# A change to a kernel

A Trainium2 kernel in raw Bass. Each change is traced through the code before it is run; then its result is given, and at the end why.

## The inputs

From the reference program:

~~~python
kernel_name = 'mk_gnn_preln_d2_gnn_r8_703ef8'
~~~

The reference program's inputs, by name, type and shape:

~~~text
x: float32 [6250, 256]
src: int32 [106250]
dst: int32 [106250]
edge_weight: float32 [106250]
L0_gnn_ln6_g: float32 [256]
L0_gnn_ln6_b: float32 [256]
L0_gnn_W6: float32 [256, 256]
L0_gnn_b6: float32 [256]
L0_gnn_ln7_g: float32 [256]
L0_gnn_ln7_b: float32 [256]
L0_gnn_W7: float32 [256, 256]
L0_gnn_b7: float32 [256]
L0_gnn_Wp: float32 [256, 256]
L0_gnn_bp: float32 [256]
L1_gnn_gat_W: float32 [256, 256]
L1_gnn_att_src: float32 [4, 64]
L1_gnn_att_dst: float32 [4, 64]
L1_gnn_gat_bias: float32 [256]
L1_gnn_prelu1_a: float32 [256]
L1_gnn_Wq: float32 [256, 256]
L1_gnn_bq: float32 [256]
L1_gnn_Wk: float32 [256, 256]
L1_gnn_bk: float32 [256]
L1_gnn_Wv: float32 [256, 256]
L1_gnn_bv: float32 [256]
L1_gnn_Wskip: float32 [256, 256]
L1_gnn_bskip: float32 [256]
L1_gnn_prelu2_a: float32 [256]
~~~

## The kernel

This version passes the check below. Parts that the changes do not touch are left out, as marked.

~~~python
from contextlib import ExitStack
import concourse.bass as bass
from concourse import mybir
F32 = mybir.dt.float32
I32 = mybir.dt.int32
I16 = mybir.dt.int16
ALU = mybir.AluOpType
ACT = mybir.ActivationFunctionType
P = 128
N = 6250
E = 106250
D = 256
H = 4
# ... lines 14 to 19 left out
NP = NT * P
NW = NP + P
ROW = 260
RW = D + 1
AGW = 264
# ... lines 25 to 51 left out
    both = eng.value_load(m.ctw[0:1, bass.ds(g * TW + TW - 1, 1)]) & TABLE_BITS
# ... lines 53 to 64 left out
def hold(m, eng):
    eng.sem_inc(m.held[str(eng.engine)], 1)
# ... lines 67 to 73 left out
def prepare(nc, m, a):
    TB = 4
    NTB = NGW // TB
    A = 8
# ... lines 78 to 82 left out
    with ExitStack() as c:
# ... lines 84 to 86 left out
        psW = c.enter_context(nc.psum_tensor("in_psW", [TB * A, 2, 512], F32))
# ... lines 88 to 122 left out
        rows = lambda t_: t_[0:NP, :].rearrange("(t p) n -> p t n", p=P)
# ... lines 124 to 129 left out
        def _(pool):
# ... lines 131 to 134 left out
            nc.gpsimd.memset(m.ident[:], 0.0).then_inc(s_set, 1)
            pool.wait_ge(s_set, 1)
            nc.gpsimd.affine_select(out=m.ident[:], in_=m.ident[:], compare_op=ALU.not_equal, fill=1.0,
# ... lines 138 to 150 left out
        def _(sp):
# ... lines 152 to 157 left out
            for k, n in enumerate(m.ROWS):
                sp.dma_start(m.rows[:, k, :], a[n].partition_broadcast(P)).then_inc(s_w, 16)
# ... lines 160 to 166 left out
            with nc.allow_non_contiguous_dma(reason="the blocks of a group's own rows and columns"):
# ... lines 168 to 187 left out
            for j in range(NLB):
# ... lines 189 to 192 left out
                sp.dma_start(rows(m.t1)[:, batch(j), :], h[:, batch(j), :]).then_inc(s_st, 16)
# ... lines 194 to 197 left out
        def _(dve):
# ... lines 199 to 213 left out
            y.chain(nc.vector.scalar_tensor_tensor(loF[:], hiF[:], -float(B), m.relW[:, 0:NC], ALU.mult, ALU.add))
            dve.wait_ge(s_set, 1)
            for t in range(NTB):
# ... lines 217 to 224 left out
                nc.vector.tensor_tensor(hi[:, t % 2], hi[:, t % 2], each(m.wF[:, 0:NC], A), ALU.mult).then_inc(s_hi, 1)
# ... lines 226 to 247 left out
            y.chain(nc.vector.scalar_tensor_tensor(cw[:, :, 5], xbw[:], 64.0, nww[:], ALU.mult, ALU.add))
            nc.vector.tensor_scalar(m.steps[:], m.iota[:, 0:NT], float(P), None, ALU.mult)
            nc.vector.memset(m.rcolW[:, NGW:NGW + 1], 0.0)
# ... lines 251 to 287 left out
            def factors(j, part_, s_sd, s_nm):
                dve.wait_ge(s_sd, j + 1)
                y.chain(nc.vector.reciprocal(r[:, part_], sd[:, part_]))
                nc.vector.scalar_tensor_tensor(nm[:, part_], mv[:, part_, :, 0], -1.0, r[:, part_], ALU.mult, ALU.mult).then_inc(s_nm, 1)
# ... lines 292 to 295 left out
            def affine(j):
                dve.wait_ge(s_nrm2, j + 1)
                y.chain(nc.vector.tensor_tensor(h[:, batch(j), :], h[:, batch(j), :],
                                                m.row("g6").unsqueeze(1).broadcast_to([P, LB, D]), ALU.mult))
# ... lines 300 to 322 left out
            nc.vector.tensor_tensor(disT[:], disT[:], posT[:], ALU.mult).then_inc(s_dis, 1)
# ... lines 324 to 327 left out
            for j in range(NLB):
                if j not in ON_ACT:
                    nc.vector.tensor_tensor(h[:, batch(j), :], h[:, batch(j), :],
                                            dis[:, batch(j)].unsqueeze(2).broadcast_to([P, LB, D]), ALU.mult).then_inc(s_scd, 1)
# ... lines 332 to 338 left out
            y.chain(nc.vector.tensor_scalar(m.mk01[:, :, 0, 1:UW], lastE[:, :, 0:UW - 1], -BIG, None, ALU.mult))
            y.chain(nc.vector.tensor_scalar(m.mk01[:, :, 1, 1:UW], lastE[:, :, 0:UW - 1][:, :, ::-1], -BIG, None, ALU.mult))
            for j, e in ((0, 0), (1, UW - 1)):
                y.chain(nc.vector.tensor_tensor(m.mkFL[:, :, j, :], rel, rel[:, :, e:e + 1].broadcast_to([P, NGW, UW]), ALU.not_equal))
            y.chain(nc.vector.tensor_scalar(m.mkFL[:], m.mkFL[:], -BIG, None, ALU.mult))
# ... lines 344 to 348 left out
            y.chain(nc.vector.tensor_tensor(mks[:, 0, 0:P], con[:], sgl[:], ALU.mult))
            y.chain(nc.vector.tensor_tensor(mks[:, 1, 0:P], nex[:], sgl[:], ALU.mult))
            y.chain(nc.vector.tensor_copy(mks[:, 2, 0:P], con[:]))
            nc.vector.tensor_scalar(mks[:], mks[:], -1.0, BIG, ALU.add, ALU.mult).then_inc(s_seg, 1)
            dve.wait_ge(s_rel2, 1)
            nc.vector.tensor_scalar(m.rcolW[:, 0:NGW], pt[:, 2, 0:NGW], m.iotap[:, 0:1], None, ALU.is_equal).then_inc(s_seg, 1)
# ... lines 355 to 361 left out
            for k in range(2):
                nc.vector.tensor_scalar(m.wqk[:, k, :], pt[:, 2 + k, 0:D + 1], float(D) ** -0.5, None, ALU.mult)
            dve.wait_ge(s_pw, 3)
            y.chain(nc.vector.tensor_scalar(m.bqk[:], pt[0:1, 1, 0:D + 1], float(D) ** -0.5, None, ALU.mult))
        @block.tensor
        def _(pe):
# ... lines 368 to 370 left out
            for t in range(NTB):
                pe.wait_ge(s_lo, t + 1)
                pe.wait_ge(s_hi, t + 1)
                to = psW[:, t // 8, t % 8 * TB * B:(t % 8 + 1) * TB * B]
# ... lines 375 to 381 left out
            for c_ in range(NCH):
                n_ = min(P, NC - c_ * P)
                to = psX[0:n_, c_ * P:c_ * P + P] if c_ < 4 else psD[0:n_, (c_ - 3) * P:(c_ - 2) * P]
                last = nc.tensor.transpose(to, m.relW[:, c_ * P:c_ * P + n_], m.ident[:])
# ... lines 386 to 412 left out
            nc.tensor.transpose(psD[:, 0:NT], disT[:], m.ident[0:NT, 0:NT]).then_inc(s_dT, 1)
# ... lines 414 to 423 left out
        def _(act):
            for j in range(NLB):
                act.dma_start(h[:, batch(j), :], rows(a["x"])[:, batch(j), :]).then_inc(s_x[j], 16)
            for k, (n0, n1) in enumerate(((0, 8), (8, NTB))):
                act.wait_ge(s_mm, n1)
                nc.scalar.activation(sums[:, n0:n1].rearrange("p t g b -> p (t g b)"),
                                     psW[:, k, 0:(n1 - n0) * TB * B], ACT.Copy).then_inc(s_sums, 1)
# ... lines 431 to 439 left out
            def first_half(j):
                normalise(j, 0, ACT.Relu, s_nm1, s_nrm1)
                act.wait_ge(s_nrm1, j + 1)
                act.dma_start(rows(m.h0)[:, batch(j), 0:D], h[:, batch(j), :]).then_inc(s_h0[j], 16)
# ... lines 444 to 463 left out
            with nc.allow_non_contiguous_dma(reason="a column of the records"):
                act.dma_start(rows(m.h0)[:, :, D], dis[:]).then_inc(s_col, 16)
# ... lines 466 to 471 left out
def gcn_layer(nc, m, tag, layer):
# ... lines 473 to 478 left out
    with ExitStack() as c:
        sb = lambda n, s, d=F32: c.enter_context(nc.sbuf_tensor(tag + n, s, d))
        sem = semaphores(nc, c, tag)
        psb = lambda n: c.enter_context(nc.psum_tensor(tag + n, [P, 512], F32))
        G = sb("G", [P, NBW, UW, D])
        oh, scol = sb("oh", [P, UW, P]), sb("scol", [P, 1])
# ... lines 485 to 494 left out
        (s_zero, s_oh, s_ohu, s_scol, s_agg, s_ev, s_done, s_own, s_add, s_chain, s_turn, s_lt, s_prod,
         s_hid, s_turn2, s_lt2, s_prod2, s_var, s_dev, s_rd, s_nrm, s_turn3, s_lt3, s_prod3, s_res, s_st) = (sem(n) for n in (
             "zero", "oh", "ohu", "scol", "agg", "ev", "done", "own", "add", "chain", "turn", "lt", "prod",
# ... lines 498 to 548 left out
        def _(dve):
            y = Tally(dve, s_chain)
            def spread(k, w, q):
                dve.wait_ge(s_ohu, w * UW + (q + 1) * QW)
                hold(m, dve)
                for u in range(q * QW, q * QW + QW):
                    nc.vector.tensor_scalar(oh[:, u, :], m.iota[:], relx[:, u:u + 1], wx[:, u:u + 1],
                                            ALU.is_equal, ALU.mult).then_inc(s_oh, 1)
            def node(n, between):
                dve.wait_ge(s_own, n * LD + LD)
                dve.wait_ge(s_ev, n + 1)
# ... lines 560 to 567 left out
                y.chain(nc.vector.scalar_tensor_tensor(o1, psO[:, 0:D], dis, bias, ALU.mult, ALU.add))
# ... lines 569 to 581 left out
                if layer == 1:
# ... lines 583 to 585 left out
                    y.chain(nc.vector.tensor_tensor(rd[:], rd[:], dis, ALU.mult))
                    y.chain(nc.vector.tensor_scalar(nb[:], src, mv[:, 0:1], rd[:, 0:1], ALU.subtract, ALU.mult))
                    y.chain(nc.vector.tensor_tensor(nb[:], nb[:], m.row("g7"), ALU.mult))
                    nc.vector.scalar_tensor_tensor(o2[:], m.row("c7"), dis, nb[:], ALU.mult, ALU.add).then_inc(s_res, 1)
# ... lines 590 to 596 left out
            with dve.Fori(0, NGW) as k:
                nwin, past = load_pack(nc, m, dve, k)
                base = past + k
                with dve.Fori(0, nwin) as i:
# ... lines 601 to 607 left out
                    def between():
                        nc.vector.tensor_tensor(scol[:], m.rcolW[:, bass.ds(k, 1)], m.first[:, bass.ds(i, 1)],
                                                ALU.mult).then_inc(s_scol, 1)
# ... lines 611 to 617 left out
        def _(pe):
            def turn(n, src, ready, done):
                pe.wait_ge(ready, n + 1)
                hold(m, pe)
                nc.tensor.transpose(psT[:, 0:P], src[:, 0:P], m.ident[:])
                nc.tensor.transpose(psT[:, P:2 * P], src[:, P:2 * P], m.ident[:]).then_inc(done, 1)
# ... lines 624 to 645 left out
            with pe.Fori(0, NGW // NBW) as t:
                for b in range(NBW):
                    nwin, past = load_pack(nc, m, pe, t * NBW + b)
                    base = past + (t * NBW + b)
                    with pe.Fori(0, nwin) as i:
                        w = base + i
                        for u in range(UW):
                            for j in between.get(u, ()):
                                step(w, j)
                            if u == 0:
                                pe.wait_ge(s_ev, w + 1)
                                hold(m, pe)
                            if u == UW - 1:
                                pe.wait_ge(s_scol, w + 1)
                                nc.tensor.matmul(ps[0:1, 0:D], scol[:], stage[:], start=False, stop=False)
                            if u % QW == 0:
                                pe.wait_ge(s_g[b][u // QW], t * (16 * QW) + 16 * QW)
                                pe.wait_ge(s_oh, w * UW + u + QW)
                            last = nc.tensor.matmul(ps[:, 0:D], oh[:, u, :], G[:, b, u, :], start=(u == 0), stop=(u == UW - 1))
                            if u % QW == QW - 1 and u < UW - 1:
                                last.then_inc(s_ohu, QW)
                        last.then_inc(s_ohu, QW)
                        for j in behind:
                            step(w, j)
            base, = load_wide(nc, m, pe, NGW, ("base",))
            for j in range(2 if layer == 1 else 6):
                step(base, j)
        @block.scalar
        def _(act):
            def evict(n, r, ready, done):
                act.wait_ge(ready, n + 1)
                hold(m, act)
                nc.scalar.activation(lt[:, r, :], psT[:, 0:D], ACT.Copy).then_inc(done, 1)
            def node(n):
                evict(n, 0, s_turn, s_lt)
                if layer == 2:
                    evict(n, 1, s_turn2, s_lt2)
                act.wait_ge(s_var, n + 1)
                hold(m, act)
                nc.scalar.activation(sd[:], mv[:, 1:2], ACT.Sqrt, bias=m.eps[:, 0:1]).then_inc(s_dev, 1)
                if layer == 2:
                    evict(n, 2, s_turn3, s_lt3)
            def result(n):
                act.wait_ge(s_rd, n + 1)
                act.wait_ge(s_st, n * ST + ST)
                act.wait_ge(s_prod3, n + 1)
                hold(m, act)
                nc.scalar.activation(t3[:], psG[:, 0:AGW], ACT.Copy, scale=rd[:, 0:1]).then_inc(s_res, 1)
            act.wait_ge(s_zero, 1)
            act.sem_inc(s_ev, 1)
            with act.Fori(0, NGW) as k:
                nwin, past = load_pack(nc, m, act, k)
                base = past + k
                with act.Fori(0, nwin) as i:
                    w = base + i
                    node(w)
                    act.wait_ge(s_ohu, (w + 2) * UW)
                    hold(m, act)
                    nc.scalar.activation(stage[:], ps[:, 0:D], ACT.Copy).then_inc(s_ev, 1)
                    if layer == 2:
                        result(w)
                act.sem_inc(s_done, 1)
            base, = load_wide(nc, m, act, NGW, ("base",))
            node(base)
            if layer == 2:
                result(base)
def gat_layer(nc, m):
    tag = "g3_"
    LD, ST, NQ = 16, 48, UW // QW
    GL = UW * 16
    SW = HC + 1
    with ExitStack() as c:
        sb = lambda n, s, d=F32: c.enter_context(nc.sbuf_tensor(tag + n, s, d))
        sem = semaphores(nc, c, tag)
        psb = lambda n, s: c.enter_context(nc.psum_tensor(tag + n, s, F32))
        G, Gp = sb("G", [P, NBW, UW, AGW]), sb("Gp", [P, 2, UW, AGW])
        oh, ohT = sb("oh", [P, 2, UW, P]), sb("ohT", [P, UW, P])
        relx, relz, scol, stage = sb("relx", [P, UW]), sb("relz", [P, UW]), sb("scol", [P, H]), sb("stage", [P, AGW])
        win, winx, mkr = sb("win", [P, 2, H]), sb("winx", [P, H]), sb("mkr", [H, 2, 3 * (P + 1)])
        relb = sb("relb", [P, 2, UW * P], I16)
        L, F, W, M, W2 = (sb(n, [P, H, UW]) for n in ("L", "F", "W", "M", "W2"))
        T, z, mkx = sb("T", [P, 2, H, UW]), sb("z", [P, H, UW + 1]), sb("mkx", [P, 2, H, UW])
        run, In, Lb, Out = sb("run", [H, P + 1]), sb("In", [H, P]), sb("Lb", [H, P + 1]), sb("Out", [H, P])
        pf, rec, e = sb("pf", [1, H]), sb("rec", [P, AGW]), sb("e", [P, 2, H])
        v, v2, t4, lt, q_ = sb("v", [P, D]), sb("v2", [P, D]), sb("t4r", [P, RW]), sb("lt", [P, 2, P]), sb("q", [P, RW])
        skip = sb("skip", [P, D])
        mx, ls, m2, ab, sm, rs = (sb(n, [P, H]) for n in ("mx", "ls", "m2", "ab", "sm", "rs"))
        psA, psP, ps, psN, psO, psR = (psb("psA", [P, 512]), psb("psP", [P, 512]), psb("ps", [P, 512]), psb("psN", [P, 512]),
# ... lines 734 to 740 stand in the diff
        s_win = [sem(f"win{b}") for b in range(2)]
        s_rb = [sem(f"rb{b}") for b in range(2)]
        (s_zero, s_relx, s_oh, s_hT, s_pa, s_aq, s_pw, s_agx, s_ev, s_scol, s_pf, s_mkx, s_L, s_F, s_s1, s_rt, s_run, s_Lb, s_In,
         s_s2, s_cpy, s_bt, s_edge, s_W2, s_M, s_z, s_exp, s_lastM, s_gp, s_xch, s_xoh, s_xpa, s_xpu, s_xwin, s_own,
         s_node, s_ex, s_exn, s_e, s_used, s_red, s_x1, s_turn, s_lt, s_prod, s_res, s_st) = (sem(n) for n in (
             "zero", "relx", "oh", "hT", "pa", "aq", "pw", "agx", "ev", "scol", "pf", "mkx", "L", "F", "s1", "rt", "run", "Lb", "In",
             "s2", "cpy", "bt", "edge", "W2", "M", "z", "exp", "lastM", "gp", "xch", "xoh", "xpa", "xpu", "xwin", "own",
             "node", "ex", "exn", "e", "used", "red", "x1", "turn", "lt", "prod", "res", "st"))
        block = c.enter_context(nc.Block())
        heads = lambda t_: t_.rearrange("p u (h c) -> p u h c", h=H)
        uh = lambda t_: t_.rearrange("p h u -> p u h")
        flat = lambda t_: t_.rearrange("p h u -> p (h u)")
        cols = lambda t_, k: t_[:, bass.ds(k * UW, UW)]
        KN = 9
        def passes(eng, body):
            body(0, 0, 0, 0, None)
            with nc.Fori(0, (NGW - 1) // NLOOP, engines=bass.OrderedEngineSet([eng.engine]), hint_back_edge=True) as t:
                past = None
                for j in range(1, NLOOP + 1):
                    past = body(t * NLOOP + j, t * (NLOOP // NBW) + j // NBW, t * (NLOOP // 2) + j // 2, j % NBW, past)
            past = None
            for k in range((NGW - 1) // NLOOP * NLOOP + 1, NGW + 1):
                past = body(k, k // NBW, k // 2, k % NBW, past)
        def parts(k):
            if not isinstance(k, int):
                return True, True, True
            return k < NGW, k >= 1, k + 1 < NGW
        @block.gpsimd
        def _(pool):
            nc.gpsimd.memset(run[:], -BIG)
            nc.gpsimd.memset(Lb[:], -BIG)
            nc.gpsimd.memset(t4[:], 1.0)
            nc.gpsimd.memset(stage[:], 0.0).then_inc(s_zero, 1)
            for g in range(NGW):
                b = g % NBW
                if g >= NBW:
                    pool.wait_ge(s_gp, (g - NBW + 1) * NQ)
                for u in range(UW):
                    pool.indirect_dma_start(G[:, b, u, :], None, m.t3, IOA(ap=m.srcI[:, g * UW + u:g * UW + u + 1],
                                                                           axis=0)).then_inc(s_g[b], 16)
        @block.sync
        def _(sp):
            def load(start):
                sp.dma_start(rec[:], m.t3[bass.ds(start, P), :]).then_inc(s_own, 16)
            def store(n, start):
                sp.wait_ge(s_res, n + 1)
                sp.wait_ge(s_st, n * ST + ST)
                hold(m, sp)
                sp.dma_start(m.t4[bass.ds(start, P), :], t4[:]).then_inc(s_st, 16)
                sp.dma_start(m.qk[bass.ds(start, P), :], q_[:]).then_inc(s_st, 16)
                sp.dma_start(m.sk[bass.ds(start, P), :], skip[:]).then_inc(s_st, 16)
            def turn(n, start, before):
                sp.wait_ge(s_used, n + 1)
                hold(m, sp)
                load(start)
                store(n, before)
            def places(k, b):
                sp.dma_start(relb[:, b % 2, :], m.relrow[bass.ds(k * (UW * P), UW * P)].partition_broadcast(P)).then_inc(s_rb[b % 2], 16)
            def window(k, r):
                d0, = load_wide(nc, m, sp, k, ("d0",))
                sp.dma_start(win[:, r, :], m.t3[bass.ds(d0, P), ROW:AGW]).then_inc(s_win[r], 16)
            def row_masks(k, r):
                sp.dma_start(mkr[:, r, :], m.rmask[bass.ds(k * (3 * (P + 1)), 3 * (P + 1))].partition_broadcast(H)).then_inc(s_mk[r], 16)
            def body(k, kq, kh, b, past):
                logits, agg, lead = parts(k)
                if lead:
                    if agg:
                        sp.wait_ge(s_s2, k)
                        hold(m, sp)
                    row_masks(k + 1, (b + 1) % 2)
                if not isinstance(k, int) or k + 2 < NGW:
                    sp.wait_ge(s_pa, k + 1)
                    hold(m, sp)
                    window(k + 2, b % 2)
                if logits:
                    d0, = load_wide(nc, m, sp, k, ("d0",))
                    nwin, xb = load_pack(nc, m, sp, k)
# ... lines 818 to 847 left out
        def _(dve):
# ... lines 849 to 876 left out
            def node_maxima(n):
                y.at(n * KN)
                dve.wait_ge(s_own, n * LD + LD)
                dve.wait_ge(s_ev, n + 1)
# ... lines 881 to 884 left out
                y.chain(nc.vector.tensor_scalar(mx[:], sums[:, :, HC], 0.0, -BIG, ALU.is_equal, ALU.mult))
                y.k += 1
                nc.vector.scalar_tensor_tensor(ls[:], ls[:], 0.2, ls[:], ALU.mult, ALU.max).then_inc(s_node, 1)
                y.chain(nc.vector.tensor_tensor(mx[:], mx[:], stage[:, ROW:AGW], ALU.add))
                y.chain(nc.vector.tensor_tensor(m2[:], mx[:], ls[:], ALU.max))
                nc.vector.tensor_tensor(e[:, 0], mx[:], m2[:], ALU.subtract)
                nc.vector.tensor_tensor(e[:, 1], ls[:], m2[:], ALU.subtract).then_inc(s_ex, 1)
            def node_factors(n):
                y.at(n * KN + 5)
                sums = hv(stage[:, 0:ROW])
                dve.wait_ge(s_exn, n + 1)
                hold(m, dve)
                y.chain(nc.vector.tensor_tensor(ab[:], sums[:, :, HC], e[:, 0], ALU.mult))
                y.chain(nc.vector.scalar_tensor_tensor(sm[:], ab[:], 1e-16, e[:, 1], ALU.add, ALU.add))
                y.chain(nc.vector.reciprocal(rs[:], sm[:]))
                nc.vector.tensor_tensor(e[:], e[:], rs[:].unsqueeze(1).broadcast_to([P, 2, H]), ALU.mult).then_inc(s_e, 1)
            def node_rows(n):
                y.at(n * KN + 8)
                sums = hv(stage[:, 0:ROW])
                dve.wait_ge(s_e, n + 1)
                dve.wait_ge(s_used, n + 1)
                hold(m, dve)
                for h in range(H):
                    last = nc.vector.scalar_tensor_tensor(v[:, h * HC:h * HC + HC], sums[:, h, 0:HC], e[:, 0, h:h + 1],
                                                          v2[:, h * HC:h * HC + HC], ALU.mult, ALU.add)
                last.then_inc(s_red, 1)
                dve.wait_ge(s_red, n + 1)
                hold(m, dve)
                y.chain(nc.vector.tensor_tensor(v[:], v[:], m.row("gat_bias"), ALU.add))
            def node_prelu(n):
                dve.wait_ge(s_st, n * ST + ST)
                hold(m, dve)
                nc.vector.scalar_tensor_tensor(t4[:, 0:D], v[:], 0.0, m.row("prelu1"), ALU.min, ALU.mult).then_inc(s_x1, 1)
                dve.wait_ge(s_x1, n * 2 + 1)
                hold(m, dve)
                nc.vector.scalar_tensor_tensor(t4[:, 0:D], v[:], 0.0, t4[:, 0:D], ALU.max, ALU.add).then_inc(s_x1, 1)
            def node_all(n):
                node_maxima(n)
                node_factors(n)
                node_rows(n)
                node_prelu(n)
            def logits_more(k, b, nwin, xb, xb1):
                hold(m, dve)
                with dve.If(nwin > 1):
                    with dve.Fori(1, nwin) as i:
                        dve.wait_ge(s_agx, xb1 + 1)
                        hold(m, dve)
                        extra_turned(b, i, xb + xb1 + i - 1)
                        dve.wait_ge(s_xpa, xb + i + 1)
                        hold(m, dve)
                        nc.vector.tensor_tensor(uh(L[:]), uh(L[:]), psA[:, 0:H * UW].rearrange("p (u h) -> p u h", h=H),
                                                ALU.add).then_inc(s_xpu, 1)
                        dve.wait_ge(s_xpu, xb + i)
                        hold(m, dve)
            def aggregate_more(k, nwin, xb, filled, scored):
                hold(m, dve)
                with dve.If(nwin > 1):
                    with dve.Fori(1, nwin) as i:
                        dve.wait_ge(s_agx, xb + i)
                        dve.wait_ge(s_pa, scored)
                        hold(m, dve)
                        extra_hot(k, i, filled + i - 1, xb + i - 1)
                        node_all(xb + k + i)
                        hold(m, dve)
            def weigh(b, q):
                us = slice(q * QW, q * QW + QW)
                part = lambda t_: heads(t_[:, :, 0:ROW])[:, us, :, 0:HC]
                nc.vector.tensor_tensor(part(Gp[:, b % 2]), part(G[:, b]), uh(p)[:, us].unsqueeze(3).broadcast_to([P, QW, H, HC]),
                                        ALU.mult).then_inc(s_gp, 1)
            def body(k, kq, kh, b, past):
                logits, agg, lead = parts(k)
                r = b % 2
                nwin, xb = load_pack(nc, m, dve, k)
                nwin1, xb1, n1 = 1, 0, 0
                if agg:
                    nwin1, xb1 = past or load_pack(nc, m, dve, k - 1)
                    n1 = xb1 + (k - 1)
                if logits:
                    dve.wait_ge(s_g[b], kq * GL + GL)
                    dve.wait_ge(s_pa, k + 1)
# ... lines 965 to 975 stand in the diff
                    nc.vector.scalar_tensor_tensor(L[:], L[:], 0.2, L[:], ALU.mult, ALU.max).then_inc(s_L, 1)
                if lead:
                    dve.wait_ge(s_oh, k * NQ + NQ)
                    hold(m, dve)
                    nc.vector.tensor_copy(relx[:], cols(m.relW, k + 1)).then_inc(s_relx, 1)
                if logits:
                    dve.wait_ge(s_mkx, k + 1)
                    dve.wait_ge(s_L, k * 2 + 2)
                    hold(m, dve)
                    nc.vector.tensor_tensor_scan(flat(F[:]), flat(mkx[:, 0]), flat(L[:]), -BIG, ALU.add, ALU.max).then_inc(s_F, 1)
                    dve.wait_ge(s_F, k + 1)
                    hold(m, dve)
                    nc.vector.tensor_tensor_scan(flat(W[:])[:, ::-1], flat(mkx[:, 1]), flat(F[:])[:, ::-1], -BIG,
                                                 ALU.add, ALU.max).then_inc(s_s1, 1)
                if agg:
                    node_maxima(n1)
                if lead:
                    if agg:
                        dve.wait_ge(s_agx, xb1 + 1)
# ... lines 995 to 1000 stand in the diff
                    hold(m, dve)
                    nc.vector.tensor_tensor_scan(run[:, 1:P + 1], mkr[:, r, 0:128], psR[0:H, P:2 * P], run[:, 0:1],
                                                 ALU.add, ALU.max).then_inc(s_run, 1)
                    nc.vector.tensor_tensor_scan(Lb[:, 0:P][:, ::-1], mkr[:, r, 129:257][:, ::-1], psR[0:H, 0:P][:, ::-1], -BIG,
                                                 ALU.add, ALU.max).then_inc(s_Lb, 1)
                    dve.wait_ge(s_run, k + 1)
                    hold(m, dve)
                    nc.vector.tensor_tensor(In[:], run[:, 0:P], mkr[:, r, 258:386], ALU.add).then_inc(s_In, 1)
                    dve.wait_ge(s_Lb, k + 1)
                    hold(m, dve)
                    nc.vector.tensor_tensor(Out[:], Lb[:, 1:P + 1], mkr[:, r, 259:387], ALU.add).then_inc(s_s2, 1)
                    dve.wait_ge(s_In, k + 1)
                    hold(m, dve)
                    nc.vector.tensor_copy(run[:, 0:1], run[:, P:P + 1]).then_inc(s_cpy, 1)
                if agg:
                    node_factors(n1)
                if lead:
                    dve.wait_ge(s_relx, k + 2)
                    for q in range(NQ):
                        one_hot(k + 1, b + 1, q)
                if logits:
                    dve.wait_ge(s_bt, k + 1)
                    hold(m, dve)
                    edge = m.mkFL[:, bass.ds(k, 1)].rearrange("p a j u -> p (a j) u")
                    nc.vector.tensor_tensor(T[:], edge.unsqueeze(2).broadcast_to([P, 2, H, UW]),
                                            psB.unsqueeze(3).broadcast_to([P, 2, H, UW]), ALU.add).then_inc(s_edge, 1)
                    dve.wait_ge(s_edge, k + 1)
                    if agg:
                        dve.wait_ge(s_lastM, k)
                    hold(m, dve)
                    nc.vector.tensor_tensor(W2[:], T[:, 0], W[:], ALU.max).then_inc(s_W2, 1)
                    dve.wait_ge(s_W2, k + 1)
                    hold(m, dve)
                    nc.vector.tensor_tensor(M[:], W2[:], T[:, 1], ALU.max).then_inc(s_M, 1)
                    dve.wait_ge(s_M, k + 1)
                    dve.wait_ge(s_cpy, k + 1)
                    hold(m, dve)
                    nc.vector.tensor_tensor(z[:, :, 0:UW], L[:], M[:], ALU.subtract)
                    nc.vector.tensor_tensor(z[:, :, UW], psB[:, 0], M[:, :, 0], ALU.subtract).then_inc(s_z, 1)
                if agg:
                    node_rows(n1)
                    node_prelu(n1)
                    aggregate_more(k - 1, nwin1, xb1, xb + nwin - 1 + xb1, k + 2 if lead else NGW)
                if logits:
                    if not (isinstance(k, int) and k < 2):
                        dve.wait_ge(s_aq, (k - 1) * NQ)
                    if agg:
                        dve.wait_ge(s_agx, xb1 + 1)
                    hold(m, dve)
                    nc.vector.tensor_tensor(Gp[:, r, :, ROW:AGW], uh(M[:]),
                                            cols(m.lastE, k).unsqueeze(2).broadcast_to([P, UW, H]), ALU.mult).then_inc(s_lastM, 1)
                    dve.wait_ge(s_exp, k + 1)
                    hold(m, dve)
                    for q in range(NQ):
                        weigh(b, q)
                return nwin, xb
            dve.wait_ge(s_zero, 1)
            dve.sem_inc(s_agx, 1)
            nc.vector.tensor_copy(relx[:], m.relW[:, 0:UW]).then_inc(s_relx, 1)
            dve.wait_ge(s_relx, 1)
            for q in range(NQ):
                turned_hot(0, 16, q)
            for q in range(NQ):
                one_hot(0, 0, q)
            passes(dve, body)
            base, = load_wide(nc, m, dve, NGW, ("base",))
            node_all(base)
        @block.tensor
        def _(pe):
            def score(k, kh, b, q):
                if q == 0:
                    pe.wait_ge(s_win[b % 2], kh * 16 + 16)
                pe.wait_ge(s_hT, k * NQ + q + 1)
                hold(m, pe)
                for u in range(q * QW, q * QW + QW):
                    last = nc.tensor.matmul(psA[:, u * H:u * H + H], ohT[:, u, :], win[:, b % 2, :], start=True, stop=True)
                if q == NQ - 1:
                    last.then_inc(s_pa, 1)
            def node_turn(n):
                pe.wait_ge(s_x1, n * 2 + 2)
                hold(m, pe)
                for j in range(2):
                    last = nc.tensor.transpose(psN[:, j * P:j * P + P], t4[:, j * P:j * P + P], m.ident[:])
                last.then_inc(s_turn, 1)
                nc.tensor.matmul(psW[:], m.ident[:], m.rows[:, 0:2, :], start=True, stop=True)
            def node_multiply(n):
                pe.wait_ge(s_lt, n + 1)
                hold(m, pe)
                for j in range(2):
                    nc.tensor.matmul(psO[:, 0:RW], lt[:, j, :], m.wqk[:, j, :], start=(j == 0), stop=False)
                nc.tensor.matmul(psO[:, 0:RW], m.ones[0:1, :], m.bqk[:], start=False, stop=True)
                for j in range(2):
                    nc.tensor.matmul(psK[:, 0:D], lt[:, j, :], m.wsk[:, j, :], start=(j == 0), stop=False)
                nc.tensor.matmul(psK[:, 0:D], m.ones[0:1, :], m.bsk[:], start=False, stop=True).then_inc(s_prod, 1)
            def body(k, kq, kh, b, past):
                logits, agg, lead = parts(k)
                b1 = (b - 1) % 2
                nwin1, xb1, n1 = 1, 0, 0
                if agg:
                    nwin1, xb1 = past or load_pack(nc, m, pe, k - 1)
                    n1 = xb1 + (k - 1)
                def add(q):
                    if q == 0:
                        pe.wait_ge(s_ev, n1 + 1)
                        pe.wait_ge(s_pw, k)
                    pe.wait_ge(s_gp, (k - 1) * NQ + q + 1)
                    hold(m, pe)
                    for u in range(q * QW, q * QW + QW):
                        if u == UW - 1:
                            pe.wait_ge(s_scol, k)
                            for h in range(H):
                                nc.tensor.matmul(ps[0:1, h * SW:h * SW + SW], scol[:, h:h + 1], stage[:, h * SW:h * SW + SW],
                                                 start=False, stop=False)
                        last = nc.tensor.matmul(ps[:, 0:AGW], oh[:, b1, u, :], Gp[:, b1, u, :], start=(u == 0), stop=(u == UW - 1))
                    last.then_inc(s_aq, 1)
                if agg:
# ... lines 1117 to 1123 stand in the diff
                        with pe.Fori(1, nwin) as i:
                            e0 = xb + i - 1
                            pe.wait_ge(s_xoh, xb + xb1 + i)
                            hold(m, pe)
                            pe.wait_ge(s_xwin, e0 * 16 + 16)
                            hold(m, pe)
                            for u in range(UW):
                                last = nc.tensor.matmul(psA[:, u * H:u * H + H], ohT[:, u, :], winx[:], start=True, stop=True)
                            last.then_inc(s_xpa, 1)
                if agg:
                    add(0)
                if logits:
                    pe.wait_ge(s_s1, k + 1)
                    hold(m, pe)
                    nc.tensor.transpose(psR[0:H, 0:P], W[:, :, 0], m.ident[:])
                    nc.tensor.transpose(psR[0:H, P:2 * P], W[:, :, UW - 1], m.ident[:]).then_inc(s_rt, 1)
                if agg:
                    for q in range(1, NQ):
                        add(q)
                if logits:
                    pe.wait_ge(s_s2, k + 1)
                    hold(m, pe)
                    nc.tensor.transpose(psB[:, 0], In[:], m.ident[0:H, 0:H])
                    nc.tensor.transpose(psB[:, 1], Out[:], m.ident[0:H, 0:H]).then_inc(s_bt, 1)
                if lead:
# ... lines 1149 to 1155 stand in the diff
                if agg:
                    with pe.If(nwin1 > 1):
                        with pe.Fori(1, nwin1) as i:
                            pe.wait_ge(s_ev, n1 + i + 1)
                            pe.wait_ge(s_xoh, xb + nwin - 1 + xb1 + i)
                            hold(m, pe)
                            for u in range(UW):
                                last = nc.tensor.matmul(ps[:, 0:AGW], ohT[:, u, :], Gp[:, b1, u, :], start=(u == 0), stop=(u == UW - 1))
                            last.then_inc(s_agx, 1)
                            node_turn(n1 + i)
                            node_multiply(n1 + i)
                return nwin, xb
            for q in range(NQ):
                score(0, 0, 0, q)
            passes(pe, body)
            base, = load_wide(nc, m, pe, NGW, ("base",))
            node_turn(base)
            node_multiply(base)
        @block.scalar
        def _(act):
            def node_exp(n):
                act.wait_ge(s_ex, n + 1)
                hold(m, act)
                nc.scalar.activation(e[:], e[:], ACT.Exp).then_inc(s_exn, 1)
            def node_own(n):
                act.wait_ge(s_e, n + 1)
                hold(m, act)
                for h in range(H):
                    last = nc.scalar.activation(v2[:, h * HC:h * HC + HC], rec[:, h * SW:h * SW + HC], ACT.Copy, scale=e[:, 1, h:h + 1])
                last.then_inc(s_used, 1)
            def node_evict(n):
                act.wait_ge(s_turn, n + 1)
                hold(m, act)
                nc.scalar.activation(lt[:].rearrange("p j e -> p (j e)"), psN[:, 0:D], ACT.Copy).then_inc(s_lt, 1)
            def node_result(n):
                act.wait_ge(s_st, n * ST + ST)
                act.wait_ge(s_prod, n + 1)
                hold(m, act)
                nc.scalar.activation(q_[:], psO[:, 0:RW], ACT.Copy)
                nc.scalar.activation(skip[:], psK[:, 0:D], ACT.Copy).then_inc(s_res, 1)
            def finish(n):
                act.wait_ge(s_red, n + 1)
                hold(m, act)
                nc.scalar.activation(stage[:], ps[:, 0:AGW], ACT.Copy).then_inc(s_ev, 1)
            def masks(k):
                nc.scalar.activation(mkx[:], m.mk01[:, bass.ds(k, 1)].rearrange("p a j u -> p (a j) u")
                                     .unsqueeze(2).broadcast_to([P, 2, H, UW]), ACT.Copy).then_inc(s_mkx, 1)
            def body(k, kq, kh, b, past):
                logits, agg, lead = parts(k)
                nwin1, xb1, n1 = 1, 0, 0
                if agg:
                    nwin1, xb1 = past or load_pack(nc, m, act, k - 1)
                    n1 = xb1 + (k - 1)
                nwin, xb = load_pack(nc, m, act, k)
                if agg:
                    node_exp(n1)
                if lead:
                    act.wait_ge(s_s1, k + 1)
                    hold(m, act)
                    masks(k + 1)
                if agg:
                    node_own(n1)
                if logits:
                    act.wait_ge(s_z, k + 1)
                    if agg:
                        act.wait_ge(s_pf, k)
                    hold(m, act)
                    nc.scalar.activation(p, z[:, :, 0:UW], ACT.Exp)
                    nc.scalar.activation(pf[:], z[0:1, :, UW], ACT.Exp).then_inc(s_exp, 1)
                    if not (isinstance(k, int) and k < 2):
                        act.wait_ge(s_aq, (k - 1) * NQ)
                    if agg:
                        act.wait_ge(s_agx, xb1 + 1)
                    hold(m, act)
                    nc.scalar.activation(heads(Gp[:, b % 2, :, 0:ROW])[:, :, :, HC], uh(z[:, :, 0:UW]), ACT.Exp).then_inc(s_pw, 1)
                if agg:
                    act.wait_ge(s_aq, k * NQ)
                    finish(n1)
                if agg:
                    node_evict(n1)
                    node_result(n1)
                    with act.If(nwin1 > 1):
                        with act.Fori(1, nwin1) as i:
                            node_exp(n1 + i)
                            node_own(n1 + i)
                            act.wait_ge(s_agx, xb1 + i + 1)
                            hold(m, act)
                            finish(n1 + i)
                            node_evict(n1 + i)
                            node_result(n1 + i)
                return nwin, xb
            act.wait_ge(s_zero, 1)
            act.sem_inc(s_ev, 1)
# ... lines 1249 to 1255 left out
def transformer_layer(nc, m):
# ... lines 1257 to 1259 left out
    with ExitStack() as c:
        sb = lambda n, s, d=F32: c.enter_context(nc.sbuf_tensor(tag + n, s, d))
        sem = semaphores(nc, c, tag)
        psb = lambda n, s: c.enter_context(nc.psum_tensor(tag + n, s, F32))
        G = sb("G", [P, NBW, UW, RW])
        oh, ohT, ohx = sb("oh", [P, 4, UW, P]), sb("ohT", [P, UW, P]), sb("ohx", [P, UW, P])
        relx, relz, scol, stage = sb("relx", [P, 2, UW]), sb("relz", [P, UW]), sb("scol", [P, 2]), sb("stage", [P, RW])
# ... lines 1267 to 1275 left out
        psA, ps, psN, psO, psR = (psb("psA", [P, 2, 512]), psb("ps", [P, 2, 512]), psb("psN", [P, 512]),
                                   psb("psO", [P, 512]), psb("psR", [P, 512]))
        psB, psF = psR[:, 256:258], psR[:, 272:273]
# ... lines 1279 to 1282 left out
        (s_zero, s_relx, s_oh, s_hT, s_pa, s_pu, s_aq, s_ok, s_agx, s_ev, s_scol, s_pf, s_F, s_s1, s_rt, s_run, s_Lb, s_In,
         s_s2, s_cpy, s_bt, s_edge, s_W2, s_M, s_z, s_exp, s_gp, s_xch, s_xoh, s_xop, s_xpa, s_xpu, s_xwin, s_own,
         s_sum, s_x1, s_base, s_turn, s_lt, s_prod, s_out, s_res, s_st) = (sem(n) for n in (
             "zero", "relx", "oh", "hT", "pa", "pu", "aq", "ok", "agx", "ev", "scol", "pf", "F", "s1", "rt", "run", "Lb", "In",
# ... lines 1287 to 1383 left out
        def _(dve):
# ... lines 1385 to 1405 left out
            def dot(b, u, into, counter):
                nc.vector.tensor_tensor_reduce(out=junk[:, u % 2, :], in0=G[:, b, u, :], in1=psA[:, u % 2, 0:RW], scale=1.0, scalar=0.0,
                                               op0=ALU.mult, op1=ALU.add, accum_out=into[:, u:u + 1]).then_inc(counter, 1)
            def node_sum(n):
                dve.wait_ge(s_ev, n + 1)
# ... lines 1411 to 1416 left out
            def node_scale(n):
                dve.wait_ge(s_sum, n * 2 + 2)
                hold(m, dve)
                nc.vector.tensor_scalar(an[:], stage[:], rs[:, 0:1], None, ALU.mult).then_inc(s_x1, 1)
            def node_base(n):
# ... lines 1422 to 1424 left out
                nc.vector.scalar_tensor_tensor(base_[:], m.row("bv"), an[:, D:RW], skip[:], ALU.mult, ALU.add).then_inc(s_base, 1)
# ... lines 1426 to 1430 left out
            def node_halves(n):
# ... lines 1432 to 1435 left out
                nc.vector.scalar_tensor_tensor(v[:], v[:], 0.0, m.row("prelu2"), ALU.min, ALU.mult).then_inc(s_out, 1)
# ... lines 1437 to 1475 left out
            def row_forward(k, r, kh):
# ... lines 1477 to 1481 left out
                nc.vector.tensor_tensor_scan(run[:, 1:P + 1], mkr[:, r, 0:128], psR[0:1, P:2 * P], run[:, 0:1],
                                             ALU.add, ALU.max).then_inc(s_run, 1)
            def row_backward(r):
                nc.vector.tensor_tensor_scan(Lb[:, 0:P][:, ::-1], mkr[:, r, 129:257][:, ::-1], psR[0:1, 0:P][:, ::-1], -BIG,
# ... lines 1486 to 1515 left out
            def carry_column(k, r):
                dve.wait_ge(s_pf, k + 1)
                hold(m, dve)
                nc.vector.tensor_scalar(scol[:, r:r + 1], psF, m.rcolW[:, bass.ds(k, 1)], None, ALU.mult).then_inc(s_scol, 1)
# ... lines 1520 to 1609 left out
        def _(pe):
            def node_turn(n):
                pe.wait_ge(s_x1, n + 1)
                hold(m, pe)
                for j in range(2):
                    last = nc.tensor.transpose(psN[:, j * P:j * P + P], an[:, j * P:j * P + P], m.ident[:])
# ... lines 1616 to 1622 left out
            def body(k, kq, kh, b, past):
# ... lines 1624 to 1636 left out
                def add(u):
                    if u % QW == 0:
                        pe.wait_ge(s_gp, (k - 2) * NQ + u // QW + 1)
                    if u == UW - 1:
                        pe.wait_ge(s_ev, n2 + 1)
                        hold(m, pe)
                        pe.wait_ge(s_scol, k - 1)
                        nc.tensor.matmul(ps[0:1, r, 0:RW], scol[:, b % 2:b % 2 + 1], stage[:], start=False, stop=False)
# ... lines 1645 to 1647 left out
                def row_turn():
                    pe.wait_ge(s_s1, k)
                    hold(m, pe)
                    nc.tensor.transpose(psR[0:1, 0:P], W[:, 0:1], m.ident[:])
                    nc.tensor.transpose(psR[0:1, P:2 * P], W[:, UW - 1:UW], m.ident[:]).then_inc(s_rt, 1)
                def row_back():
                    pe.wait_ge(s_s2, k)
                    hold(m, pe)
                    nc.tensor.transpose(psB[:, 0:1], In[:], m.ident[0:1, 0:1])
                    nc.tensor.transpose(psB[:, 1:2], Out[:], m.ident[0:1, 0:1]).then_inc(s_bt, 1)
                def carry_factor():
                    pe.wait_ge(s_exp, k)
                    hold(m, pe)
                    nc.tensor.matmul(psF, m.ones[0:1, :], p[0:1, r1, UW:UW + 1], start=True, stop=True).then_inc(s_pf, 1)
# ... lines 1662 to 1696 left out
                if agg:
                    with pe.If(nwin2 > 1):
                        with pe.Fori(1, nwin2) as i:
                            node_turn(n2 + i)
                            node_multiply(n2 + i)
                            pe.wait_ge(s_ev, n2 + i + 1)
# ... lines 1703 to 1716 left out
        def _(act):
            def node(n):
                act.wait_ge(s_turn, n + 1)
                hold(m, act)
                nc.scalar.activation(lt[:].rearrange("p j e -> p (j e)"), psN[:, 0:D], ACT.Copy).then_inc(s_lt, 1)
            def finish(n, r):
                act.wait_ge(s_x1, n + 1)
                hold(m, act)
                nc.scalar.activation(stage[:], ps[:, r, 0:RW], ACT.Copy).then_inc(s_ev, 1)
# ... lines 1726 to 1731 left out
            def body(k, kq, kh, b, past):
# ... lines 1733 to 1741 left out
                if chain:
                    act.wait_ge(s_z, k)
                    if not (isinstance(k, int) and k < 3):
                        act.wait_ge(s_pf, k - 2)
# ... lines 1746 to 1769 left out
            act.sem_inc(s_ev, 1)
# ... lines 1771 to 1773 left out
def build(nc, a, out):
    with ExitStack() as c:
# ... lines 1776 to 1778 left out
        m.ident, m.ones, m.iota = sb("ident", [P, P]), sb("ones", [P, P]), sb("iota", [P, P])
# ... lines 1780 to 1782 left out
        m.steps, m.rcolW = sb("steps", [P, NT]), sb("rcolW", [P, NGW + 1])
# ... lines 1784 to 1786 left out
        m.rows = sb("rows", [P, len(m.ROWS), D])
        m.row = lambda n: m.rows[:, m.ROWS.index(n), :]
# ... lines 1789 to 1821 left out
    after = per(dst[2:], UW - 1).copy()
# ... lines 1823 to 1844 left out
~~~

## The check

Each version is built for the chip and then run in the instruction-level simulator with its race detector on. The run must end, and the outputs must be finite and agree with the reference within bounds. A version can fail by a data race, a semaphore race, a deadlock, NaN or inf, wrong values, a read of memory that it has not written, or a refusal by the build. The simulator fills memory that was never written with NaN and refuses most reads of bytes that still belong to an earlier tile.

## Change 1, to the kernel above

~~~diff
--- before.py
+++ after.py
@@ -734,7 +734,7 @@
                                        psb("psO", [P, 512]), psb("psR", [P, 512]))
         psW, psK = psb("psW", [P, 512]), psb("psK", [P, 512])
         psB = psR[:, 256:256 + 2 * H].rearrange("p (j h) -> p j h", j=2)
-        psF = psR[:, 272:272 + H]
+        psF = psN[:, 272:272 + H]
         p = psP[:, 0:H * UW].rearrange("p (h u) -> p h u", h=H)
         s_g = [sem(f"gath{b}") for b in range(NBW)]
         s_mk = [sem(f"mk{b}") for b in range(2)]
@@ -965,11 +965,6 @@
                     hold(m, dve)
                     nc.vector.tensor_tensor(uh(L[:]), heads(G[:, b, :, 0:ROW])[:, :, :, HC],
                                             psA[:, 0:H * UW].rearrange("p (u h) -> p u h", h=H), ALU.add).then_inc(s_L, 1)
-                if agg:
-                    dve.wait_ge(s_pf, k)
-                    dve.wait_ge(s_ev, n1 + 1)
-                    hold(m, dve)
-                    nc.vector.tensor_scalar(scol[:], psF, m.rcolW[:, bass.ds(k - 1, 1)], None, ALU.mult).then_inc(s_scol, 1)
                 if logits:
                     dve.wait_ge(s_L, k * 2 + 1)
                     logits_more(k, b, nwin, xb, xb1)
@@ -995,6 +990,11 @@
                         hold(m, dve)
                     for q in range(NQ):
                         turned_hot(b + 1, (kh + b % 2) * 16 + 16, q)
+                if agg:
+                    dve.wait_ge(s_pf, k)
+                    dve.wait_ge(s_ev, n1 + 1)
+                    hold(m, dve)
+                    nc.vector.tensor_scalar(scol[:], psF, m.rcolW[:, bass.ds(k - 1, 1)], None, ALU.mult).then_inc(s_scol, 1)
                 if logits:
                     dve.wait_ge(s_mk[r], kh * 16 + 16)
                     dve.wait_ge(s_rt, k + 1)
@@ -1117,7 +1117,6 @@
                     pe.wait_ge(s_exp, k)
                     hold(m, pe)
                     nc.tensor.matmul(psF, m.ones[0:1, :], pf[:], start=True, stop=True).then_inc(s_pf, 1)
-                    nc.tensor.matmul(psW[:], m.ident[:], m.rows[:, 0:2, :], start=True, stop=True)
                 nwin, xb = load_pack(nc, m, pe, k)
                 if logits:
                     with pe.If(nwin > 1):
@@ -1149,7 +1148,8 @@
                     for q in range(NQ):
                         score(k + 1, kh + (b % 2), b + 1, q)
                 if logits:
-                    nc.tensor.matmul(psW[:], m.ident[:], m.rows[:, 0:2, :], start=True, stop=True)
+                    for j in range(2):
+                        nc.tensor.matmul(psW[:], m.ident[:], m.rows[:, 0:2, :], start=True, stop=True)
                 if agg:
                     node_turn(n1)
                     node_multiply(n1)
~~~

### Trace

1. The diff, hunk by hunk.
   - `psF` moves from `psR[:, 272:276]` to `psN[:, 272:276]` (H=4, fp32).
   - In the DVE `body`, the `scol` block leaves its place between the first `s_L` add and `logits_more`.
   - The same block (waits `s_pf`, `s_ev`; increment of `s_scol`) returns after `turned_hot`, before the `s_mk`/`s_rt` waits.
   - PE drops one `psW` matmul after the `psF` matmul.
   - PE's later `psW` matmul under `if logits` becomes two.

2. Extent. `psN` is [P, 512], one 2 KiB bank. Turns use columns 0:256 (bytes 0–1023) and `psF` uses bytes 1088–1103. There is no byte overlap and no new allocation. DVE may read PSUM, and `scol` stays in SBUF.

3. Does the `psF` matmul collide with ACT's read of `psN[:, 0:D]`? At k=1 no node turn has happened. At k=2, PE body 1 has issued `node_turn(n)` and then `node_multiply(n)`, whose `pe.wait_ge(s_lt, n + 1)` is met only by ACT's completed evict. The body 2 `psF` matmul comes after that wait. With nwin1=3, the trips i=1,2 also end in `node_multiply(n1 + i)`, so the last evict is covered. The last body, k=NGW, follows the same order. Closed by the `s_lt` wait.

4. Can a turn overwrite the bank while DVE reads `psF`? The last `add` of body k contains `pe.wait_ge(s_scol, k)`, raised by the DVE instruction that read `psF`. `node_turn(n1)` is later on PE. At k=1 the count is 1; at k=7 it is 7. ACT's evict needs `s_turn` from that turn, so an ACT/DVE read pair on the bank is ordered as well.

5. Accumulation bits: the Trainium skill's PSUM page says a first matmul clears bits over the whole bank and quadrants. `psF` uses `start=True, stop=True`, and the turns are standalone transposes, so `psN` holds no open sum. In `ps`, `start=(u == 0)` is untouched. Data outside the written columns is kept, and `psF` is read before the next turn anyway.

6. Would the later read have been unsafe in `psR`? PE writes `psR[0:H, ...]` after `s_s1 >= k+1`, before DVE now reads `psF`. The new bank removes that collision. In `psR`, the scans still wait `s_rt`, and the T and z operations still follow `s_bt`.

7. Reuse of `scol`: PE reads it in body k-1, and DVE rewrites it after `s_pf >= k`. That increment belongs to a matmul after all body k-1 matmuls, which complete in order. The wait moved with the write. `pf` is still guarded by ACT's `act.wait_ge(s_pf, k)`.

8. Did intervening DVE work rely on the departed waits?
   - `logits_more` rewrites `ohT`: score reads are covered by `s_pa >= k+1`, and extra aggregation by `s_agx >= xb1+1`.
   - `relx` has `s_oh`.
   - F needs `s_mkx` and `s_L`.
   - W's previous PE reads passed `s_rt` in body k-1.
   - `node_maxima` has its own `s_ev` wait; its `e` was last read by work behind `s_used` and `s_red`.
   - `turned_hot` follows the `s_agx` wait, and score reads are again covered by `s_pa`.
   
   No printed access loses its only order.

9. Deadlock: PE's last `add` now needs DVE past F, W, `node_maxima` and `turned_hot`. The printed waits there need `s_pa` k+1 (PE body k-1), `s_mkx` k+1 (ACT body k-1), `s_own` and `s_ev` (earlier nodes), and `s_agx` (earlier extras). `logits_more` needs `s_xpa`, issued by PE before `add(0)`. `s_pf` k is issued first in PE body k. DVE reaches `scol` before waiting `s_rt`, while PE issues the `s_rt` transposes before the last `add`. No cycle is seen. The inside of `turned_hot` and part of SP's body are left out, so they are not guessed at.

10. Edges: k=0 has `agg` false, so there is no `scol`. k=NGW-1 has `lead` false, but the block is under its own `if agg`. k=NGW has `logits` false and still runs it. There is one increment per k from 1 to NGW, matching `s_scol >= k`. `rcolW[:, k-1]` is unchanged.

11. `psW`: each matmul writes 512 fp32 columns, exactly one bank, from `m.rows[:, 0:2, :]`. No printed line in this layer reads `psW`. PE order covers the repeated writes, and no semaphore rode on the removed instruction. The new `j` is local to `body`.

12. Weighing: no fault follows from the printed lines. The riskiest new access is DVE's `psF` read in the bank shared with turns and evicts, closed on one side by `s_lt` in `node_multiply` and on the other by `pe.wait_ge(s_scol, k)`. The remaining doubt is the unseen waits in `turned_hot`. The version is expected to pass.

Verdict before the run: it passes the check (chance of passing: 90 in 100).

### Result

The version passed the check. It also gave the right result on a Trainium2 chip.

## Why change 1 passed

A near version failed with a data race:

~~~text
PsumBankConflict: PSUM bank conflict (core 0): DVE READ(g3_psR) and the earlier PE WRITE(g3_psR) both use PSUM bank 5, partitions 0-31, and nothing orders them: the earlier instruction is PE instruction #2889 and engine DVE is only synchronized with PE instructions through #2883.
Prior Instruction I-18068 :  PE Matmult out=[dt.float32@g3_psR_set+128:[[512, 4], [1, 128]]] in=[dt.float32@ident_set:[[128, 128], [1, 128]], dt.float32@g3_W_set+15:[[64, 128], [16, 4]]] start_tensor_calc=True stop_tensor_calc=True is_transpose=True tile_size=(128, 32) tile_position=(0, 0)  update:S[g3_rt]++1
[cut]
~~~

From that version to this one:

~~~diff
--- before.py
+++ after.py
@@ -735,5 +735,5 @@
         psW, psK = psb("psW", [P, 512]), psb("psK", [P, 512])
         psB = psR[:, 256:256 + 2 * H].rearrange("p (j h) -> p j h", j=2)
-        psF = psR[:, 272:272 + H]
+        psF = psN[:, 272:272 + H]
         p = psP[:, 0:H * UW].rearrange("p (h u) -> p h u", h=H)
         s_g = [sem(f"gath{b}") for b in range(NBW)]
~~~

The move puts DVE's read `nc.vector.tensor_scalar(scol[:], psF, ...)` after the scan that raises `s_s1`. PE waits `pe.wait_ge(s_s1, k + 1)` and then transposes `W[:, :, 0]` and `W[:, :, UW - 1]` into `psR`, so that wait no longer covers the read. DVE waits for `s_rt` only after it.

The near version kept `psF` in `psR`. Its message names the PE write at `g3_psR_set+128`, from W+15, updating `g3_rt`: the second transpose. The DVE instruction is not named. It is likely the `psF` read, since the scans wait for `s_rt` and the later `psB` readers for `s_bt`. The columns are disjoint, yet the message reports a bank conflict. The Trainium skill's PSUM page gives the same rule, by bank and quadrant. In the kernel before the move, DVE read `psF` before that scan, so `s_s1` protected it.

`psF = psN[:, 272:272 + H]` leaves the bank PE is writing. In `psN` the next PE write is `node_turn(n1)`, behind `pe.wait_ge(s_scol, k)` in the last `add`, which only the DVE read meets. On the other side `pe.wait_ge(s_lt, n + 1)` in `node_multiply` ends ACT's evict before the next `psF` matmul.

The trace in hindsight. The forecast was right. Steps 3 and 4 decided it: `s_lt` orders ACT's evict before the next `psF` matmul, and `s_scol` orders DVE's read before the next turn. Step 6 named the very conflict that the near version reported. Steps 9 and 12 left the inside of `turned_hot` open, and step 9 part of the SP body. The pass shows that no deadlock or race arose there in the checked run. The correct result on the chip is a separate observation.

To carry over. When a PSUM read is moved later past an increment that releases another engine, check every write that increment releases into the same bank, even at disjoint columns. If the operand changes bank instead, check the order against the new bank's writers and readers on both sides.
